# A change to a kernel

A Trainium2 kernel in raw Bass. Each change is traced through the code before it is run; then its result is given, and at the end why.

## The inputs

The reference program's inputs, by name, type and shape:

~~~text
L0_attn_x: float32 [16, 256, 128]
L0_attn_Wq: float32 [128, 128]
L0_attn_bq: float32 [128]
L0_attn_Wk: float32 [128, 128]
L0_attn_bk: float32 [128]
L0_attn_Wv: float32 [128, 128]
L0_attn_bv: float32 [128]
L0_attn_Wo: float32 [128, 128]
L0_attn_bo: float32 [128]
L0_ffn_norm1_w: float32 [128]
L0_ffn_norm2_w: float32 [128]
L0_ffn_wq: float32 [128, 128]
L0_ffn_wk: float32 [128, 128]
L0_ffn_wv: float32 [128, 128]
L0_ffn_wo: float32 [128, 128]
L0_ffn_router_w: float32 [128, 8]
L0_ffn_sh_gate: float32 [128, 256]
L0_ffn_sh_up: float32 [128, 256]
L0_ffn_sh_down: float32 [256, 128]
L0_ffn_e_gate: float32 [8, 128, 256]
L0_ffn_e_up: float32 [8, 128, 256]
L0_ffn_e_down: float32 [8, 256, 128]
L1_attn_W: float32 [400, 128]
L1_ffn_router_w: float32 [8, 128]
L1_ffn_router_b: float32 [8]
L1_ffn_experts_inter: float32 [7, 128, 512]
L1_ffn_experts_out: float32 [7, 512, 128]
~~~

## The kernel

This version passes the check below. Parts that the changes do not touch are left out, as marked.

~~~python
import functools
from collections import namedtuple
from contextlib import ExitStack
import concourse.bass as bass
from concourse import mybir
import numpy as np
F32 = mybir.dt.float32
F16 = mybir.dt.float16
BF16 = mybir.dt.bfloat16
I32 = mybir.dt.int32
U32 = mybir.dt.uint32
ALU = mybir.AluOpType
# ... lines 13 to 16 left out
NB, S, D = 16, 256, 128
NT = NB * S
NTILE = NT // P
TC = S // P
H, DH = 16, 8
# ... lines 22 to 80 left out
class Choice:
# ... lines 82 to 95 left out
    def step(self, dve, lk, cst, part, k):
        n = part.stop - part.start
# ... lines 98 to 101 left out
        logits, pr, ex, p2, sc = (x[:, part, :] for x in (self.logits, self.pr, self.ex, self.p2, self.sc))
        one, two, gap = self.one[:, part], self.two[:, part], self.gap[:, part]
        mask = self.mask[:, part, :]
        sel = [self.sel[:, c, part, :] for c in range(2)]
        m = [self.m[:, c, part] for c in range(2)]
# ... lines 107 to 113 left out
        elif k in (3, 9):
            lk(dve.tensor_reduce(two, sc, AX.X, ALU.max))
        elif k in (4, 10):
# ... lines 117 to 162 left out
SHIFT_LAST = 31
SPREAD = ((0, 3), (1, 2), (0, 2))
BANK_A = ("T", "QK", "V", "PR")
BANK_B = ("MXb", "OTb", "MXa", "YT", "OTa")
SOFT_AT = {"T": -43, "QK": -37, "V": -31, "PR": 46, "MXb": 2, "OTb": 29, "MXa": -8, "YT": 43, "OTa": 22}
# ... lines 168 to 171 left out
def soft_layers(nc, region, take, X, XB, cst, QK, Vx, weights, experts, split, down_w, arriving, loaded, w, cstb,
# ... lines 173 to 176 left out
    with ExitStack() as ctx:
# ... lines 178 to 191 left out
        half = sb("half", [P, 3, TC], F32)
# ... lines 193 to 253 left out
        def sync(sp, guests):
            def shift(t, a):
# ... lines 256 to 274 left out
            for t in STEPS:
                if has(t):
                    shift(t, 1)
                if has(t + 2):
                    spread(t + 2, (0,))
                if has(t + 1):
                    shift(t + 1, 0)
# ... lines 282 to 285 left out
                guests.get(t, nobody)()
        def gpsimd(pool, guests):
            pool.memset(half[:, 0:2, :], -0.5)
            pool.memset(half[:, 2, :], 0.5).then_inc(s_late, 1)
            pool.wait_ge(s_late, 1)
            def normalized(t):
                kind, b = t // NB, t % NB
                pool.wait_ge(s_ln, 5 * t + 5)
                used = slice(0, 1 + 2 * kind)
                pool.tensor_tensor(rs[:, used, :], ve[:, used, :], half[:, used, :], ALU.pow).then_inc(s_y, 1)
                pool.wait_ge(s_y, 2 * t + 1)
                reach(pool, full["T"], t)
                if kind == 1:
                    pool.tensor_tensor(ratio[:, b * TC:b * TC + TC], rs[:, 0, :], rs[:, 2, :], ALU.mult)
                for c in range(TC):
                    last = pool.tensor_scalar(y[:, c, :], rows_of(X, b)[c], mv[:, c, 0:1], rs[:, kind, c:c + 1],
                                              ALU.subtract, ALU.mult)
                last.then_inc(s_y, 1)
                if kind == 1:
# ... lines 305 to 312 left out
            def residual(b):
                pool.wait_ge(s_lp, 5 * b + 5)
                pool.tensor_tensor(prs[:], pve[:], half[:, 0, :], ALU.pow).then_inc(s_post, 1)
# ... lines 316 to 335 left out
            for t in STEPS:
                for u in range(NU):
# ... lines 338 to 347 left out
                    guests.get((t, u), nobody)()
# ... lines 349 to 361 left out
        def scalar(act, guests):
# ... lines 363 to 367 left out
            def turned_in(t):
                reach(act, full["T"], t + 1)
                reach(act, full["V"], t)
# ... lines 371 to 383 left out
            def values(t):
                reach(act, full["V"], t + 1)
# ... lines 386 to 388 left out
                wide = spaced("V", t)
# ... lines 390 to 393 left out
                last.then_inc(free["V"], 1)
# ... lines 395 to 408 left out
            for t in STEPS:
                for u in range(NU):
# ... lines 411 to 434 left out
                    guests.get((t, u), nobody)()
# ... lines 436 to 447 left out
        def take_out(dve, t):
            kind, b = t // NB, t % NB
            dve.wait_ge(full["PR"], t + 1)
            ps = spaced("PR", t)
            if kind == 0:
# ... lines 453 to 455 left out
            else:
# ... lines 457 to 459 left out
                reach(dve, free["V"], t + 1)
# ... lines 461 to 471 left out
        def vector(dve, guests):
            def moments(t):
                kind, b = t // NB, t % NB
                if kind == 1:
# ... lines 476 to 486 left out
                if kind == 1:
# ... lines 488 to 518 left out
            for t in STEPS:
                for u in range(NU):
# ... lines 521 to 534 left out
                    if u == 5 and has(t + 3):
                        moments(t + 3)
                    guests.get((t, u), nobody)()
# ... lines 538 to 564 left out
        def times_v(pe, t, g):
# ... lines 566 to 568 left out
            if g == 0:
                pe.wait_ge(free["V"], t + 1)
# ... lines 571 to 587 left out
        def tensor(pe, guests):
            def transposes(t):
# ... lines 590 to 592 left out
                guests.get(("T", t), nobody)()
# ... lines 594 to 606 left out
            def values(t):
                bank_free(pe, "V", t)
                for c in range(TC):
                    last = pe.matmul(spaced("V", t)[:, c, 0:D + NE * (t // NB)], yT[:, c * P:(c + 1) * P],
                                     weights[t // NB]["wv"][:], start=True, stop=True)
                last.then_inc(full["V"], 1)
# ... lines 613 to 619 left out
            def both_scores(t, u):
# ... lines 621 to 632 left out
                for k in range(2):
# ... lines 634 to 640 left out
                    for c in range(TC):
                        rows = slice(c * P, (c + 1) * P)
                        cols = slice(c * S, (c + 1) * S)
                        if has(t + 1):
                            part = slice(band, band + SHIFT_LAST)
                            scored = pe.matmul(score_ps[:, k, cols], QK[part, new, g, 0, rows], QK[part, new, g, 1, :],
                                               start=True, stop=True)
                        if has(t):
                            part = slice(other, other + 32)
                            turned = pe.matmul(st_ps[:, (NS * t + n) % 3, cols], QK[part, old, g, 1, rows],
                                               QK[part, old, g, 0, :], start=True, stop=True)
# ... lines 652 to 655 left out
            for t in STEPS:
                for u in range(NU):
# ... lines 658 to 684 left out
                    guests.get((t, u), nobody)()
        return Soft(sync, gpsimd, scalar, vector, tensor, drain_scalar, drain_vector, drain_tensor,
                    s_late, s_max, s_exp, s_os, s_down_w, free)
POWER_A = ("T", "QK", "V", "RT", "RL")
POWER_B = ("CS", "OT0", "OT2", "OT1")
POWER_AT = {"T": -14, "CS": -7, "QK": -13, "V": -10, "OT0": 14, "OT2": 13, "OT1": 15, "RT": 32, "RL": 33}
MULT_BY_DVE = ()
Power = namedtuple("Power", "sync spread spread_decays gpsimd scalar vector tensor guest_gpsimd guest_scalar guest_vector guest_tensor")
def power_layer(nc, low, weighted_in, top, take, X, cst, cstb, QK, Vx, w, Y, chosen, router, bias, yd, wi, wo, gated, dram):
# ... lines 694 to 696 left out
    UNITS = gated.UNITS
    with ExitStack() as ctx:
# ... lines 699 to 710 left out
        half = sb("half", [P, TC], F32)
# ... lines 712 to 770 left out
        s_tmp = sem("s_tmp")
# ... lines 772 to 793 left out
        def due(what, t, u):
            return [b for b in range(NB) if MOVED.get((what, b), divmod(NU * (b + 3) + AT[what], NU)) == (t, u)]
        def in_b(name, t):
            return name in POWER_B and (name, t) not in (("CS", 0), ("CS", 1))
# ... lines 798 to 801 left out
        def place_of(name, t):
            if name == "CS" and t < EARLY_CS:
# ... lines 804 to 849 left out
        def sync(sp):
            rows = yd.rearrange("(t p) d -> p t d", p=P)
            def store(t):
                sp.wait_ge(s_Y, t + 1)
                part = slice(t * TC, t * TC + TC)
                sp.dma_start(rows[:, part, 0:D], Y[:, part, :]).then_inc(s_stored, 16)
            for t in STEPS:
                if t == 2:
                    sp.wait_ge(gated.s_down, UNITS)
# ... lines 859 to 874 left out
        def fixed_rows(pool, k):
            if k == 0:
                pool.memset(half[:], -0.5).then_inc(s_zero, 1)
# ... lines 878 to 893 left out
        def guest_gpsimd(pool, what, t):
            if what == "fixed":
                fixed_rows(pool, t)
            elif what == "root":
# ... lines 898 to 900 left out
                pool.tensor_tensor(rs[:], ve[:], half[:], ALU.pow).then_inc(s_rs, 2)
            else:
                normalized(pool, t, int(what[-1]))
        def gpsimd(pool, guests):
            def normalized_out(t, c):
# ... lines 906 to 908 left out
                pool.tensor_scalar(tmp[:, c, :], yn[:, c, :], pmv[:, c, 0:1], prs[:, c:c + 1],
                                   ALU.subtract, ALU.mult).then_inc(s_tmp, 1)
            def residual(t):
                pool.wait_ge(s_tmp, 2 * t + 2)
                xt = X[:, t * TC:t * TC + TC, :]
                pool.tensor_tensor(xt, xt, tmp[:], ALU.add).then_inc(s_post, 1)
            for t in STEPS:
                for u in range(NU):
# ... lines 917 to 929 left out
                    guests.get((t, u), nobody)()
        def turned_in(act, t):
            reach(act, full["T"], t + 1)
            reach(act, full["V"], t)
# ... lines 934 to 938 left out
        def first_part(act, t):
            reach(act, full["CS"], t + 1)
            reach(act, s_m, 96 * t)
            act.activation(parts[:, 0, :], bank("CS", t)[0:H, 0:S], ACT.Copy).then_inc(s_part, 1)
        def guest_scalar(act, what, t):
            wide = bank("V").rearrange("p (c s) -> p c s", c=TC)
# ... lines 945 to 948 left out
            elif what == "V":
                act.wait_ge(full["V"], t + 1)
                act.activation(Vx[:, t, :, :, 0:DH], wide[:, :, 0:D].rearrange("p c (h d) -> p c h d", d=DH),
                               ACT.Copy).then_inc(s_ge, 2)
                act.activation(gx[:, t, :, :], wide[:, :, D:D + H], ACT.Copy).then_inc(free["V"], 1)
            elif what == "softplus":
                act.wait_ge(free["V"], EARLY_CS)
# ... lines 956 to 961 left out
            elif what == "CS":
                act.wait_ge(full["CS"], t + 1)
                act.activation(fac[:, t, :, :], bank("CS", t)[:, S:S + 2 * H].rearrange("p (a h) -> p a h", a=2),
# ... lines 965 to 969 left out
        def scalar(act, guests):
            def values(t):
                reach(act, full["V"], t + 1)
                reach(act, free["V"], t)
                wide = bank("V").rearrange("p (c s) -> p c s", c=TC)
# ... lines 975 to 978 left out
            def softplus(t):
# ... lines 980 to 989 left out
            def out_root(t):
                act.wait_ge(s_lp, 4 * t + 4)
                reach(act, s_tmp, 2 * t)
# ... lines 993 to 995 left out
            def factors(t):
                reach(act, full["CS"], t + 1)
                reach(act, s_yn, t - 2)
                act.activation(fac[:, t % 3, :, :], bank("CS")[:, S:S + 2 * H].rearrange("p (a h) -> p a h", a=2),
# ... lines 1000 to 1022 left out
            def square(n):
                act.wait_ge(s_abs, n + 1)
                reach(act, s_pv, (n - NW) // 2 + 1)
                if n == 5:
                    act.wait_ge(gated.s_up, UNITS)
# ... lines 1028 to 1034 left out
            for t in STEPS:
                for u in range(NU):
                    n = NU * t + u
                    if has(t):
                        act.wait_ge(s_decay, n + 1)
                        weighted(act, n - NE)
                        if n == 0:
                            act.wait_ge(gated.s_prod, UNITS)
# ... lines 1043 to 1059 left out
                    if u == 7 and has(t + 2):
                        softplus(t + 2)
# ... lines 1062 to 1071 left out
                    guests.get((t, u), nobody)()
        def moments(dve, t):
# ... lines 1074 to 1081 left out
            dve.tensor_tensor(HL[:, t % 3, 1:4:2, :], bank("QK").rearrange("p (a s) -> p a s", a=2),
                              HL[:, t % 3, 0:3:2, :], ALU.subtract).then_inc(free["QK"], 1)
        def decay_rows(dve, t):
            dve.wait_ge(s_part, t + 1)
            reach(dve, s_m, 96 * t)
            dve.tensor_tensor(rest[:], bank("CS", t)[0:H, 0:S], parts[:, 0, :], ALU.subtract).then_inc(free["CS"], 1)
            dve.wait_ge(free["CS"], t + 1)
# ... lines 1089 to 1091 left out
        def guest_vector(dve, what, t):
            if what == "moments":
                moments(dve, t)
# ... lines 1095 to 1098 left out
            elif what == "gates":
                dve.wait_ge(s_ge, 4 * EARLY_CS)
                reach(dve, full["CS"], t)
# ... lines 1102 to 1105 left out
        def vector(dve, guests):
            def log_gates(t):
                dve.wait_ge(s_ge, 4 * t + 4)
                reach(dve, full["CS"], t)
                x = bank("V").rearrange("p (c s) -> p c s", c=TC)[:, :, D:D + H]
                dve.scalar_tensor_tensor(lg[:], x, 0.0, ge[:], ALU.min, ALU.subtract).then_inc(free["V"], 1)
            def sums(t, g):
                if t == 0 and g == 0:
                    dve.wait_ge(gated.s_down, UNITS)
# ... lines 1115 to 1139 left out
            def normalize_early(t):
                dve.wait_ge(full["OT0"], t + 1)
                reach(dve, s_tmp, 2 * t)
# ... lines 1143 to 1168 left out
            def end_normalized():
                dve.wait_ge(s_prs, 2 * END + 2)
                dve.wait_ge(s_post, END)
                for c in range(TC):
                    dve.tensor_scalar(tmp[:, c, :], yn[:, c, :], pmv[:, c, 0:1], prs[:, c:c + 1],
                                      ALU.subtract, ALU.mult).then_inc(s_tmp, 1)
                dve.wait_ge(s_tmp, 2 * END + 2)
# ... lines 1176 to 1194 left out
            for t in STEPS:
                for u in range(NU):
                    n = NU * t + u
                    if has(t):
                        dve.wait_ge(s_S, n + 1)
                        reach(dve, s_sq, n - NA + 1)
                        if n == 3:
                            dve.wait_ge(gated.s_down, UNITS)
# ... lines 1203 to 1226 left out
                    if u == 2 and has(t + 3):
                        moments(dve, t + 3)
# ... lines 1229 to 1242 left out
                    for k in CHOOSE.get((t, u), ()):
                        choose(k)
                    guests.get((t, u), nobody)()
# ... lines 1246 to 1257 left out
        def values_in(pe, t):
            for c in range(TC):
                last = pe.matmul(bank("V")[:, c * S:c * S + D + H], yT[:, c * P:(c + 1) * P], w["wv"][:],
                                 start=True, stop=True)
            last.then_inc(full["V"], 1)
        def cumulate(pe, t):
            pe.wait_ge(s_lg if t < EARLY_CS else free["V"], t + 1)
            pe.matmul(bank("CS", t)[0:H, 0:S], lg[:, 0, :], cst[:, C_TRI:C_TRI + S], start=True, stop=False)
            pe.matmul(bank("CS", t)[0:H, P:S], lg[:, 1, :], cst[:, C_TRI:C_TRI + P], start=False, stop=True)
            heads = [lg[:, c, :].rearrange("p (j a k) -> p a j k", j=NJ, a=2) for c in range(TC)]
            pe.matmul(bank("CS", t)[:, S:S + H], cst[:, C_AFTER:C_AFTER + P], heads[0], start=True, stop=True)
            pe.matmul(bank("CS", t)[:, S + H:S + 2 * H], cst[:, C_TRI:C_TRI + P], heads[1], start=True, stop=True)\
              .then_inc(full["CS"], 1)
# ... lines 1271 to 1274 left out
        def guest_tensor(pe, name, t):
# ... lines 1276 to 1282 left out
            elif name == "V":
# ... lines 1284 to 1286 left out
        def tensor(pe, guests):
# ... lines 1288 to 1305 left out
            def decays(n):
                t, u = n // NU, n % NU
                if n < 2:
                    pe.wait_ge(gated.s_sg, UNITS - 1 + n)
# ... lines 1310 to 1315 left out
            def near_blocks(n):
# ... lines 1317 to 1321 left out
                if n < 2:
                    pe.wait_ge(gated.s_prod, UNITS)
                    pe.wait_ge(gated.s_lo, gated.TURNED)
                for k in range(2):
                    g = 2 * (u // NJ) + k
                    for c in range(TC):
                        rows = slice(c * P, (c + 1) * P)
                        o = (2 * k + c) * P
                        band = slice(32 * (u % NJ), 32 * (u % NJ) + 32)
                        decay = pe.matmul(decay_ps[:, n % 2, o:o + P], M[band, t % 2, g, 1, rows],
                                          M[band, t % 2, g, 0, rows], start=False, stop=(k == 1 and c == 1))
                        band = score_rows(u)
                        o += n % 2 * WU + near(n).start
                        pe.matmul(score_ps[:, o:o + P], QK[band, t % 3, g, 1, rows], QK[band, t % 3, g, 0, rows],
# ... lines 1336 to 1369 left out
            guests[-1, 7]()
            for t in STEPS:
                for u in range(NU):
# ... lines 1373 to 1378 left out
                    for name, place in POWER_AT.items():
                        b = t - place // NU
                        if u != place % NU or not has(b) or (name == "CS" and b < EARLY_CS):
# ... lines 1382 to 1390 left out
                        elif name == "V":
                            values_in(pe, b)
                        elif name == "CS":
# ... lines 1394 to 1408 left out
                    guests.get((t, u), nobody)()
# ... lines 1410 to 1422 left out
def load_weights(nc, region, take, cst, arriving, X, QK, Vx, w, weights, dram):
    with ExitStack() as ctx:
# ... lines 1425 to 1427 left out
        rows = region("rows", [P, len(names), D], F32)
        gates = region("gates", [H + NE, D], F32)
# ... lines 1430 to 1442 left out
        def sync(sp):
            for k, src in enumerate([dram["L0_attn_Wq"], dram["L0_attn_Wk"], dram["L0_attn_Wv"], dram["L0_attn_Wo"]]):
                sp.dma_start(rows[:, k, :], src).then_inc(s_rows, 16)
            xt = dram["L0_attn_x"].rearrange("b (c p) d -> p (b c) d", p=P)
            for k, (at, to) in enumerate(zip(arriving.CHUNKS, arriving.CHUNKS[1:])):
                sp.dma_start(X[:, at:to, :], xt[:, at:to, :]).then_inc(arriving.s_x[k], 16)
                if k == 0:
                    sp.dma_start(rows[:, 4:7, :], dram["L1_attn_W"][0:3 * D, :].rearrange("(a p) d -> p a d", a=3))\
# ... lines 1451 to 1458 left out
        def scalar(act):
            act.dma_start(cst[:], dram["constants"]).then_inc(s_rows, 16)
            act.dma_start(gates[0:H, :], dram["L1_attn_W"][3 * D:3 * D + H, :]).then_inc(s_rows, 16)
            act.dma_start(gates[H:H + NE, :], dram["L1_ffn_router_w"]).then_inc(s_rows, 16)
            for dst, name in ((weights[0]["bq"], "L0_attn_bq"), (weights[0]["bk"], "L0_attn_bk"), (bias_v, "L0_attn_bv")):
                act.dma_start(dst[:], dram[name].rearrange("(d a) -> d a", a=1)).then_inc(s_bias, 16)
            act.dma_start(bias_o[:], dram["L0_attn_bo"].rearrange("(a d) -> a d", a=1)).then_inc(s_bias, 16)
            act.dma_start(bias_r[:], dram["L1_ffn_router_b"].rearrange("(a e) -> a e", a=1)).then_inc(s_bias, 16)
            act.wait_ge(s_zero, 2)
            for k in range(3):
                act.dma_start(QK[SHIFT_LAST:P:32, k, :, 1, :], ones[:]).then_inc(s_one, 16)
# ... lines 1470 to 1475 left out
        def tensor(pe):
            pe.wait_ge(s_rows, 128)
            for k in range(len(names)):
                pe.transpose(turned[:, k, 0:P], rows[:, k, :], cst[:, 0:P]).then_inc(s_turned, 1)
            pe.transpose(turned[:, 7, 0:H + NE], gates[:], cst[0:H + NE, 0:H + NE]).then_inc(s_turned, 1)
# ... lines 1481 to 1487 left out
        def vector(dve):
            for k, name in enumerate(("wq", "wk", "wv", "wo")):
                dve.wait_ge(s_turned, k + 1)
                dve.tensor_copy(weights[0][name][:], turned[:, k, 0:P]).then_inc(s_set, 1)
            dve.wait_ge(s_turned, 8)
            dve.tensor_copy(weights[2]["wv"][:, 0:D], turned[:, 6, 0:P]).then_inc(s_set, 1)
            dve.wait_ge(s_bias, 80)
            dve.tensor_scalar(spread_v[:], cst[:, C_TRI + P:C_TRI + 2 * P], bias_v[:, 0:1], None, ALU.mult)\
               .then_inc(s_set, 1)
            dve.tensor_copy(weights[2]["wv"][:, D:D + H].rearrange("p (j a k) -> p a j k", j=NJ, a=2),
                            turned[:, 7, 0:H].rearrange("p (a j k) -> p a j k", j=NJ, a=2))
            dve.tensor_copy(w["router1"][:], turned[:, 7, H:H + NE]).then_inc(s_set, 1)
            for k, name in ((4, "wq"), (5, "wk")):
                for a in range(2):
                    dst = weights[2][name][:, 64 * a:64 * a + 64].rearrange("p (k j d) -> p j k d", k=2, j=NJ)
                    src = turned[:, k, 64 * a:64 * a + 64].rearrange("p (j k d) -> p j k d", k=2, j=NJ)
                    dve.tensor_copy(dst[:, 1:NJ, :, :], src[:, 0:NJ - 1, :, :])
                    last = dve.tensor_copy(dst[:, 0, :, :], src[:, NJ - 1, :, :])
                last.then_inc(s_set, 1)
            dve.wait_ge(s_turned, 9)
            dve.tensor_copy(weights[0]["bo"][:], turned[:, 0, 0:D]).then_inc(s_set, 1)
            dve.wait_ge(s_turned, 10)
            dve.tensor_copy(w["bias1"][:], turned[:, 1, 0:NE]).then_inc(s_set, 1)
# ... lines 1511 to 1526 left out
def route(nc, region, cst, chosen, idx_in, idx_out, pick, noop, yd, od):
    T, LATE, BY_ACT, TAIL = NTILE, slice(NTILE - 3 * TC, NTILE), 17, 8
    QUADS = (T - TAIL) // 4
    with ExitStack() as ctx:
# ... lines 1531 to 1559 left out
        part = sb("part", [P, 2, 2 * T], I32)
# ... lines 1561 to 1571 left out
        HALF, FOURTH = T, T // 2
        marks = {}
        @block.vector
        def _(dve):
# ... lines 1576 to 1588 left out
            lk(dve.tensor_scalar(part[:, 0, :], whole[:], 7, None, ALU.logical_shift_right),
               dve.tensor_scalar(part[:, 1, :], whole[:], P - 1, None, ALU.bitwise_and))
            lk(dve.tensor_copy(place[:], part[:]))
            lk(dve.tensor_scalar(away[:], place[:, 1, 0:BY_ACT], -1.0, None, ALU.mult))
            marks["away"] = lk.k
            for k in range(2):
                rows = slice(k * HALF, (k + 1) * HALF)
                lk(dve.tensor_tensor(in_tile[:, rows, :],
                                     cst[:, C_CODE:C_CODE + NSLOT].unsqueeze(1).to_broadcast([P, HALF, NSLOT]),
                                     place[:, 0, rows].unsqueeze(2).to_broadcast([P, HALF, NSLOT]), ALU.is_equal))
# ... lines 1599 to 1620 left out
        def _(pool):
# ... lines 1622 to 1634 left out
            for k in range(4):
                pool.wait_ge(s_v, marks["in_tile", k // 2])
                rows = slice(k * FOURTH, (k + 1) * FOURTH)
                pool.tensor_tensor(found[:, rows, 0, :], in_tile[:, rows, :],
# ... lines 1639 to 1664 left out
        def _(pe):
            count = ps[:, 0, 0:T * NE].rearrange("p (t e) -> p t e", e=NE)
            first = count[:, 0:T - TAIL, :].rearrange("p (q k) e -> p q k e", k=4)
# ... lines 1668 to 1672 left out
            for k in (1, 3):
                pe.matmul(first[:, :, k, :], ones[:], early[:, :, k - 1, :], start=False, stop=False)
            pe.wait_ge(s_made, 6)
            for k in (2, 3):
                pe.matmul(first[:, :, k, :], ones[:], pair[:, :, 0, :], start=False, stop=False)
# ... lines 1678 to 1703 left out
SLOTS = 256
Gated = namedtuple("Gated", "sync gpsimd scalar vector tensor soft_gpsimd soft_scalar soft_vector soft_tensor "
                   "tail_sync tail_gpsimd tail_scalar tail_vector tail_tensor zeroed scatter "
                   "UNITS SHARED SORTED TURNED EARLY s_rank ranked s_sg s_prod s_up s_down s_lo s_acc s_out s_sum stores")
def gated_layer(nc, big, small, temps, got_late, hTf, sg, prod, take, X, XB, cst, split, down_w, norm, lg, soft,
                tables, results):
    NBLK, TB, EX, FC = 8, 4, NE + 1, F0 // P
# ... lines 1711 to 1716 left out
    SHARED, SORTED = NB, sum(groups)
    UNITS = SHARED + SORTED
    EARLY = first_block[1] + 2
    PAIRS = ((0, 0), (0, 1), (1, 0))
    NSG, NPROD, RING, FRONT_RING = 3, 4, 4, 4
    MS_BY = 1.0 / D
    ORDER = []
    for h, run in enumerate(MOE_RUNS):
        begun = sum(MOE_RUNS[:h])
        ORDER += [("shared", i) for i in range(begun, begun + run)]
        if h < NPART:
            ORDER += [("sorted", s) for s in range(first_group[h], first_group[h + 1])]
    at_shared = [ORDER.index(("shared", i)) for i in range(SHARED)]
    at_sorted = [ORDER.index(("sorted", s)) for s in range(SORTED)]
    TURNING = [(kind, i if kind == "sorted" else i // 2) for kind, i in ORDER if kind == "sorted" or i % 2 == 0]
    TURNED = len(TURNING)
    def turn_of(n):
        kind, i = ORDER[n]
        return TURNING.index((kind, i if kind == "sorted" else i // 2))
    def turned_at(n):
        kind, i = ORDER[n]
        return turn_of(n) if kind == "sorted" or i % 2 == 0 else None
    with ExitStack() as ctx:
# ... lines 1740 to 1755 left out
        half = at(small, "half", [P, TB])
# ... lines 1757 to 1818 left out
        s_tmp = sem("s_tmp")
# ... lines 1820 to 1828 left out
        def released(eng, n):
            kind, i = ORDER[n]
            eng.wait_ge(s_acc if kind == "shared" else s_out, i + 1)
# ... lines 1832 to 1842 left out
        def scaled_rows(pool, b):
# ... lines 1844 to 1846 left out
            lk(pool.tensor_tensor(irs[:, b * TB:(b + 1) * TB], ms[:], half[:], ALU.pow))
# ... lines 1848 to 1850 left out
        def nothing_rows(pool):
            pool.memset(half[:], -0.5)
# ... lines 1853 to 1870 left out
            pool.indirect_dma_start(tables[h], bass.IndirectOffsetOnAxis(ap=idx[h][:, c, t:t + 1], axis=0),
                                    y[:, tiles[h].start + t, :], None).then_inc(s_sorted[h], 16)
        def gather(pool, b, k):
            h, c, i = part_of_block(b), k // TB, k % TB
            if k == 0:
                stores(pool, h)
                reach(pool, s_sum, 2 * (b - 1))
                if b == EARLY:
                    pool.wait_ge(s_down, UNITS)
            t = (b - first_block[h]) * TB + i
            pool.indirect_dma_start(results_of(b)[:, c, i, :], None, results[h],
                                    bass.IndirectOffsetOnAxis(ap=idx[h][:, c, t:t + 1], axis=0)).then_inc(arrival(b)[0], 16)
        def out_root(pool, b):
# ... lines 1884 to 1896 stand in the diff
                    if (b, k) in ROOTS:
                        out_root(pool, b - 1)
                    guests.get(("gather", b, k), nobody)()
            guests["end"]()
            out_root(pool, first_block[1] - 1)
            for b in range(first_block[1], EARLY):
                for k in range(2 * TB):
                    gather(pool, b, k)
                    if (b, k) in ROOTS:
                        out_root(pool, b - 1)
        def tail_gpsimd(pool, what, b, k=0):
            if what == "gather":
                gather(pool, b, k)
# ... lines 1910 to 1914 left out
        def halves_of(k):
            kind, i = TURNING[k]
            return hTf[:, i % FRONT_RING, :, :] if kind == "shared" else hTs[:, i % RING, :, :]
        def width_of(k):
            return TB * P if TURNING[k][0] == "shared" else SLOTS
        def last_reader(k):
            kind, i = TURNING[k]
            if kind == "sorted":
                return at_sorted[i - RING] if i >= RING else None
            return at_shared[2 * (i - FRONT_RING) + 1] if i >= FRONT_RING else None
        def turn(pe, k):
            kind, i = TURNING[k]
# ... lines 1927 to 1932 left out
            if kind == "shared":
                pe.wait_ge(s_y, ROWS_OF * (i + 1))
                rows = [y[:, i * TB + c, :] for c in range(TB)]
            else:
                pe.wait_ge(s_sin[i % RING], 16 * (i // RING + 1))
                rows = [sin[:, i % RING, c, :] for c in range(TC)]
            for c, row in enumerate(rows):
# ... lines 1940 to 1967 left out
        def expert(pe, n):
            kind, i = ORDER[n]
            if kind == "shared":
# ... lines 1971 to 1980 left out
        def down(pe, x):
# ... lines 1982 to 1988 left out
            e = owners.get(x, NE)
# ... lines 1990 to 1997 left out
        DOWNS = {4: (0, 1), 5: (2, 3)}
        COUNTING = 7
        def tensor(pe, guests):
            def hidden(n):
                kind, i = ORDER[n]
# ... lines 2003 to 2008 left out
                for weight, ps, full in ((gate_w, gate_ps, s_gate), (up_w, up_ps, s_up)):
                    if ps is up_ps:
                        reach(pe, s_prod, n - 1)
                    for c in range(FC):
                        for k, (lw, lh) in enumerate(PAIRS):
                            rows = halves_of(turn_of(n))[:, lh, :]
                            if kind == "shared":
                                rows = rows[:, i % 2 * SLOTS:(i % 2 + 1) * SLOTS]
                            last = pe.matmul(ps[:, n % 2, c * SLOTS:(c + 1) * SLOTS],
                                             weight[:, lw, columns(e, F0, c * P, P)], rows,
                                             start=(k == 0), stop=(k == 2))
                    last.then_inc(full, 1)
            for n in range(UNITS):
# ... lines 2022 to 2024 left out
                for x in DOWNS.get(n, (n - 2,) if n > 5 else ()):
                    down(pe, x)
                if n + 2 < UNITS and (turned_at(n + 2) or 0) >= 2:
# ... lines 2028 to 2030 left out
                guests.get(n, nobody)()
# ... lines 2032 to 2048 left out
        def tanh_of_logits(act, h):
            n = len(tiles[h])
            act.wait_ge(s_route, CHOSEN * (h + 1))
            act.wait_ge(s_rank, RANKED * NPART)
            reach(act, s_odds, ODDS_OF * h)
            act.activation(th[:, 0:n, :], pr[h][:], ACT.Tanh, scale=0.5).then_inc(s_tanh, 1)
        def tanh_of_spread(act, h):
            n = len(tiles[h])
            act.wait_ge(s_odds, ODDS_OF * h + 9)
            act.activation(two[:, 0:n], one[:, 0:n], ACT.Tanh, scale=0.5).then_inc(s_tanh, 1)
        def evacuate(act, x):
            s = ORDER[x][1]
            act.wait_ge(s_down, x + 1)
# ... lines 2062 to 2080 stand in the diff
                act.wait_ge(s_gate, n + 1)
                reach(act, s_prod, n - NSG + 1)
                act.activation(sg[:, n % NSG, :], gate_ps[:, n % 2, :], ACT.Silu, scale=1.0 / LIFT).then_inc(s_sg, 1)
            for n in range(UNITS):
                if n < 4:
                    soft.drain_scalar(act, n)
                for x in finished("sorted", n):
                    evacuate(act, x)
                gate(n)
                if n == 3:
                    squares(act, NBLK - 1)
                if n in TANH:
                    tanh_of_logits(act, TANH.index(n))
                if n in SPREAD_AT:
                    tanh_of_spread(act, SPREAD_AT.index(n))
                if n + 2 < UNITS and (turned_at(n + 2) or 0) >= 2:
                    high(act, turned_at(n + 2))
                guests.get(n, nobody)()
# ... lines 2099 to 2180 left out
        def weigh(dve, h, part):
# ... lines 2182 to 2185 left out
            if part == 0:
# ... lines 2187 to 2190 left out
            elif part == 1:
# ... lines 2192 to 2195 left out
            elif part == 2:
# ... lines 2197 to 2207 left out
        def add_shared(dve, x):
            i = ORDER[x][1]
            dve.wait_ge(s_down, x + 1)
            a = XB[:, TC * i:TC * i + TC, :].rearrange("p c d -> p (c d)")
            dve.scalar_tensor_tensor(a, down_ps[:, x % 2, 0:TC * D], 1.0 / LIFT, a, ALU.mult, ALU.add).then_inc(s_acc, 1)
# ... lines 2213 to 2233 left out
        def norm_added(dve, b):
            lk = Link(dve, s_l, LN_OF, b).skip_to(2 * TB + 2)
            dve.wait_ge(s_tmp, b + 1)
            xt = block_of(X, b)
            lk(dve.tensor_tensor(xt, xt, tmp[:], ALU.add))
        def tail_vector(dve, what, b):
            if what == "shared":
                add_shared(dve, b)
            elif what == "add0":
                add_chosen(dve, b, 0)
            elif what == "add1":
                add_chosen(dve, b, 1)
            elif what == "moments":
                norm_moments(dve, b)
            elif what == "shift":
                norm_shift(dve, b)
            else:
                norm_added(dve, b)
        CHOOSING, RANKING = (4, 5, 6, 10), (8, 8, 9, 10)
        WEIGHING = {13: (0, 0), 14: (0, 1), 15: (0, 2), 18: (0, 3), 21: (1, 0), 22: (1, 1), 23: (1, 2), 26: (1, 3)}
        def vector(dve, guests):
            def product(n):
                dve.wait_ge(s_sg, n + 1)
                dve.wait_ge(s_up, n + 1)
                reach(dve, s_down, n - NPROD + 1)
                dve.tensor_tensor(prod[:, n % NPROD, :], sg[:, n % NSG, :], up_ps[:, n % 2, :], ALU.mult).then_inc(s_prod, 1)
            for n in range(UNITS):
                if n < 4:
                    soft.drain_vector(dve, n)
# ... lines 2263 to 2268 stand in the diff
                    if n == place:
                        choose(dve, 1, stage)
                for stage, place in enumerate(RANKING):
                    if n == place:
                        rank(dve, 1, stage)
                if n in WEIGHING:
                    weigh(dve, *WEIGHING[n])
                guests.get(n, nobody)()
        def zeroed(pool, k):
            h, a, pairs = ZERO_PLAN[k]
            if k == 0:
                pool.wait_ge(soft.s_late, 7)
# ... lines 2281 to 2283 left out
        def load(sp, s):
# ... lines 2285 to 2289 left out
            rows = tables[h].rearrange("(g c p) d -> g p c d", c=TC, p=P)
            sp.dma_start(sin[:, s % RING, :, :], rows[j]).then_inc(s_sin[s % RING], 16)
        def store(sp, s):
            h, j = group(s)
            sp.wait_ge(s_out, s + 1)
            rows = results[h].rearrange("(g c p) d -> g p c d", c=TC, p=P)
            sp.dma_start(rows[j], ob[:, s % RING, :, :]).then_inc(s_stored[s % RING], 16)
# ... lines 2297 to 2300 left out
        def sync(sp, guests):
            for n in range(UNITS):
                for x in finished("sorted", n):
                    store(sp, ORDER[x][1])
# ... lines 2305 to 2307 left out
                guests.get(n, nobody)()
        def tail_sync(sp, x):
            store(sp, ORDER[x][1])
        return Gated(sync, gpsimd, scalar, vector, tensor, soft_gpsimd, soft_scalar, soft_vector, soft_tensor,
                     tail_sync, tail_gpsimd, tail_scalar, tail_vector, tail_tensor, zeroed, scatter,
                     UNITS, SHARED, SORTED, TURNED, EARLY, s_rank, RANKED * NPART, s_sg, s_prod, s_up, s_down, s_lo, s_acc,
# ... lines 2314 to 2318 left out
def capped_mixture(nc, region, idx_in, idx_out, pick, noop, xe, Y, X, cst, cstb, wi, wo, out, yd, od):
    NX, TB, FC, AHEAD = NE - 1, CAP // P, F1 // P, 5
    NBLK = NTILE // TB
    with ExitStack() as ctx:
# ... lines 2323 to 2365 left out
        def _(sp):
            sp.wait_ge(s_sent, 16 * TB * NX)
            rows = od[0:2 * NT, :].rearrange("(c t p) d -> c p t d", c=2, p=P)
            for n in range(NBLK):
                for c in range(2):
                    sp.dma_start(got[:, c, n * TB:(n + 1) * TB, :], rows[c, :, n * TB:(n + 1) * TB, :])\
# ... lines 2372 to 2378 left out
        def _(pool):
            pool.memset(eps[:], EPS_LN).then_inc(s_ready, 1)
            def gather(e):
# ... lines 2382 to 2392 left out
            def residual(n):
                pool.wait_ge(s_f, n + 1)
                part = slice(TB * n, TB * n + TB)
                pool.tensor_tensor(X[:, part, :], X[:, part, :], Y[:, part, :], ALU.add).then_inc(s_x, 1)
            for e in range(AHEAD):
                gather(e)
            for e in range(NX):
                scatter(e)
                if e + AHEAD < NX:
                    gather(e + AHEAD)
# ... lines 2403 to 2405 left out
        def _(pe):
# ... lines 2407 to 2421 left out
            def down(e):
                pe.wait_ge(s_hid, FC * (e + 1))
                for half in range(2):
                    if half == 0 and e >= 2:
                        pe.wait_ge(s_res, TB * (e - 1))
                    if half == 1 and e == NX - 1:
                        pe.wait_ge(s_res, TB * e)
                    for t in range(2 * half, 2 * half + 2):
# ... lines 2430 to 2444 left out
            def passed(n):
# ... lines 2446 to 2449 left out
                part = Y[:, TB * n:TB * n + TB, :].rearrange("p t d -> p (t d)")
                pe.matmul(ps[:, n, :], ident, part, start=True, stop=False)
            def gathered(n):
                pe.wait_ge(s_got[n], 32)
                for c in range(2):
                    part = got[:, c, TB * n:TB * n + TB, :].rearrange("p t d -> p (t d)")
                    last = pe.matmul(ps[:, n, :], ident, part, start=False, stop=(c == 1))
# ... lines 2457 to 2466 left out
        def _(act):
# ... lines 2468 to 2477 left out
            def root(n):
                part = slice(TB * n, TB * n + TB)
# ... lines 2480 to 2482 left out
                act.activation(lv[:], mv[:, part, 1], ACT.Ln, bias=eps[:, 0:1]).then_inc(s_rs, 1)
                act.wait_ge(s_rs, 2 * n + 1)
                act.activation(rs[:, part], lv[:], ACT.Exp, scale=-0.5).then_inc(s_rs, 1)
# ... lines 2486 to 2493 left out
            for n in range(NBLK):
                root(n)
# ... lines 2496 to 2499 left out
        def _(dve):
# ... lines 2501 to 2523 left out
            def shift(n):
                dve.wait_ge(s_rs, 2 * n + 2)
                part = slice(TB * n, TB * n + TB)
                dve.scalar_tensor_tensor(nm[:, part], mv[:, part, 0], -1.0, rs[:, part], ALU.mult, ALU.mult)\
                   .then_inc(s_nm, 1)
            for n in range(NBLK):
# ... lines 2530 to 2535 left out
                if n >= 1:
                    shift(n - 1)
            shift(NBLK - 1)
def build(nc, dram, out):
    with ExitStack() as ctx:
# ... lines 2541 to 2559 left out
        QK = sb("QK", [P, 3, NG, 2, S], F16)
        with ExitStack() as c1:
            take = semaphores(nc, c1)
            region = Region(nc, nc.sbuf_base, nc.sbuf_usable_end)
            first = region.at
# ... lines 2565 to 2583 left out
            over_split = Region(nc, first, front)
# ... lines 2585 to 2588 left out
            tables = [nc.dram_tensor(f"sorted{h}", [SLOTS * groups_of(h), D], F32).ap() for h in range(len(MOE_PARTS))]
            results = [nc.dram_tensor(f"mixed{h}", [SLOTS * groups_of(h), D], F32).ap() for h in range(len(MOE_PARTS))]
# ... lines 2591 to 2595 left out
            yd = nc.dram_tensor("tokens", [NT, D + 2], F32).ap()
            od = nc.dram_tensor("expert_outputs", [2 * NT + P, D], F32).ap()
# ... lines 2598 to 2612 left out
            def _(pool):
                def guest(what, t):
                    return lambda: power.guest_gpsimd(pool, what, t)
                def head(what, b):
                    return lambda: gated.soft_gpsimd(pool, what, b)
                def several(*calls):
                    return lambda: [call() for call in calls]
                def moved(some):
                    return lambda: [gated.scatter(pool, 0, k) for k in some]
                load.gpsimd(pool)
                heads = {(-3, 0): head("nothing", 0), (1, 7): head("tables", 0)}
                for k in range(ZERO_PIECES):
                    heads[2 + k // 2, 2 + k % 2 * 2] = functools.partial(gated.zeroed, pool, k)
                for b in range(7):
                    heads[19 + 2 * b, 3] = head("rows", b)
                count, c = 2 * 4 * MOE_PARTS[0], COUNTED
                places = [(c, 6), (c, 7), (c + 1, 0), (c + 1, 1), (c + 1, 2), (c + 1, 6), (c + 1, 7)]
                places += [(c + 2, u) for u in range(4)]
                places += [(t, u) for t in range(c + 2, SOFT_STEPS) for u in range(8) if (t, u) >= (c + 2, 6)]
                for k in range(count):
                    heads[places[k]] = several(moved((k,)), heads.get(places[k], nobody))
# ... lines 2634 to 2641 stand in the diff
                for n, (b, k) in enumerate((b, k) for b in LATE for k in range(8)):
                    tail[n // 2, (3, 7)[n % 2]] = functools.partial(gated.tail_gpsimd, pool, "gather", b, k)
                for b, t in zip(LATE, (4, 8)):
                    tail[t, 5] = functools.partial(gated.tail_gpsimd, pool, "root", b)
                power.gpsimd(pool, tail)
            @block.scalar
            def _(act):
                def guest(what, t):
                    return lambda: power.guest_scalar(act, what, t)
                def front(*turns):
                    return lambda: [gated.soft_scalar(act, "turn", k) for k in turns]
                def squares(b):
# ... lines 2654 to 2669 stand in the diff
            @block.vector
            def _(dve):
                def guest(what, t):
                    return lambda: power.guest_vector(dve, what, t)
                def head(what, *stages):
                    return lambda: [gated.soft_vector(dve, what, k) for k in stages]
                def tail(*calls):
                    return lambda: [gated.tail_vector(dve, what, b) for what, b in calls]
                def several(*calls):
                    return lambda: [call() for call in calls]
                heads = {(-3, 5): lambda: load.vector(dve), (-1, 6): lambda: load.route_vector(dve, 0),
                         (0, 0): lambda: load.route_vector(dve, 1), (last, 2): head("low", 0, 1)}
                heads.update({(COUNTED - 1, 1): head("choose", 0), (COUNTED - 1, 3): head("choose", 1),
                              (COUNTED - 1, 5): head("choose", 2), (COUNTED, 1): head("rank", 0),
# ... lines 2684 to 2699 stand in the diff
                         (1, 0): tail(("add1", 5)), (1, 1): tail(("added", 4)),
                         (1, 2): tail(("moments", 5)), (1, 6): tail(("shift", 5)), (2, 1): tail(("added", 5))}
                for b, t in zip(LATE, (4, 8)):
                    after.update({(t, 0): tail(("add0", b)), (t, 2): tail(("add1", b)), (t, 4): tail(("moments", b)),
                                  (t, 6): tail(("shift", b)), (t + 1, 0): tail(("added", b))})
                power.vector(dve, after)
            @block.tensor
            def _(pe):
                def guest(name, t):
                    return lambda: power.guest_tensor(pe, name, t)
                def head(what, *turns):
                    return lambda: [gated.soft_tensor(pe, what, k) for k in turns]
                load.tensor(pe)
# ... lines 2713 to 2716 left out
                gated.tensor(pe, {43: guest("T", 0), 45: guest("QK", 0), 47: guest("V", 0), 49: guest("T", 1),
                                  51: guest("QK", 1), 53: guest("V", 1), 56: guest("CS", 0), 58: guest("CS", 1)})
                power.tensor(pe, {(-1, 7): lambda: gated.tail_tensor(pe, gated.UNITS - 2),
                                  (0, 1): lambda: gated.tail_tensor(pe, gated.UNITS - 1)})
# ... lines 2721 to 2729 left out
def kernel(**inputs):
# ... lines 2731 to 2736 left out
    for name, a in list(inputs.items()) + [("constants", constant_table())]:
        a = _np.ascontiguousarray(a)
        arrays[f"in_{name}_dram"] = a
        dram[name] = nc.dram_tensor(f"in_{name}_dram", a.shape, _mybir.dt.from_np(a.dtype), kind="ExternalInput").ap()
    out = nc.dram_tensor("out_0_dram", (NB, S, D), _mybir.dt.float32, kind="ExternalOutput").ap()
# ... lines 2742 to 2744 left out
~~~

## The check

Each version is built for the chip and then run in the instruction-level simulator with its race detector on. The run must end, and the outputs must be finite and agree with the reference within bounds. A version can fail by a data race, a semaphore race, a deadlock, NaN or inf, wrong values, a read of memory that it has not written, or a refusal by the build. The simulator fills memory that was never written with NaN and refuses most reads of bytes that still belong to an earlier tile.

## Change 1, to the kernel above

~~~diff
--- before.py
+++ after.py
@@ -1884,13 +1884,13 @@
             pool.wait_ge(s_l, LN_OF * b + 2 * TB + 1)
             reach(pool, s_tmp, b)
             pool.tensor_tensor(rs[:], ve[:], half[:], ALU.pow).then_inc(s_rs, 1)
-        ROOTS = ((1, 4), (2, 6), (3, 6))
+        ROOTS = ((1, 3), (2, 6), (3, 7))
         def gpsimd(pool, guests):
             scaled_rows(pool, NBLK - 1)
+            for k in range(7):
+                guests["fixed", k]()
             for k in range(2 * len(tiles[1])):
                 scatter(pool, 1, k)
-            for k in range(7):
-                guests["fixed", k]()
             for b in range(first_block[1]):
                 for k in range(2 * TB):
                     gather(pool, b, k)
@@ -2062,19 +2062,24 @@
             reach(act, s_stored[s % RING], 16 * (s // RING))
             act.activation(ob[:, s % RING, :, :].rearrange("p c d -> p (c d)"), down_ps[:, x % 2, 0:TC * D], ACT.Copy)\
                .then_inc(s_out, 1)
-        def norm_rows(act, b):
+        def norm_rows(act, b, some=range(TB)):
             act.wait_ge(s_l, LN_OF * b + 2 * TB + 2)
-            for c in range(TB):
+            for c in some:
                 last = act.activation(tmp[:, c, :], XB[:, b * TB + c, :], ACT.Identity, bias=nm[:, c:c + 1],
                                       scale=rs[:, c:c + 1])
-            last.then_inc(s_tmp, 1)
+            if some.stop == TB:
+                last.then_inc(s_tmp, 1)
         def tail_scalar(act, what, x):
             if what == "evacuate":
                 evacuate(act, x)
+            elif what == "first":
+                norm_rows(act, x, range(0, 2))
+            elif what == "second":
+                norm_rows(act, x, range(2, TB))
             else:
                 norm_rows(act, x)
         def finished(kind, n):
-            return [x for x in ({5: (0, 1), 6: (2, 3)}.get(n, (n - 3,) if n > 6 else ())) if ORDER[x][0] == kind]
+            return [n - 3] if n > 6 and ORDER[n - 3][0] == kind else []
         TANH, SPREAD_AT = (11, 19), (16, 24)
         def scalar(act, guests):
             def gate(n):
@@ -2263,6 +2268,8 @@
                 for x in finished("shared", n):
                     add_shared(dve, x)
                 product(n)
+                for x in DOWNS.get(n, ()):
+                    add_shared(dve, x)
                 if n + 2 < UNITS and (turned_at(n + 2) or 0) >= 2:
                     low(dve, turned_at(n + 2))
                 for stage, place in enumerate(CHOOSING):
@@ -2634,8 +2641,7 @@
                 soft.gpsimd(pool, heads)
                 gated.gpsimd(pool, {**{("fixed", k): guest("fixed", k) for k in range(7)},
                                     ("gather", 2, 2): several(guest("root", 0), guest("norm0", 0), guest("norm1", 0)),
-                                    ("gather", 2, 7): guest("root", 1),
-                                    ("gather", 3, 1): several(guest("norm0", 1), guest("norm1", 1)),
+                                    ("gather", 3, 2): several(guest("root", 1), guest("norm0", 1), guest("norm1", 1)),
                                     "end": several(guest("root", 2), guest("norm0", 2), guest("norm1", 2))})
                 tail = {(0, 5): functools.partial(gated.tail_gpsimd, pool, "root", 4),
                         (1, 4): functools.partial(gated.tail_gpsimd, pool, "root", 5)}
@@ -2654,16 +2660,19 @@
                     return lambda: gated.soft_scalar(act, "squares", b)
                 def rows(b):
                     return lambda: gated.tail_scalar(act, "rows", b)
+                def half(part, b):
+                    return lambda: gated.tail_scalar(act, part, b)
                 def several(*calls):
                     return lambda: [call() for call in calls]
                 load.scalar(act)
                 heads = {(19 + 2 * b, 1): squares(b) for b in range(7)}
                 heads[last, 1] = several(front(0, 1), heads[last, 1])
                 soft.scalar(act, heads)
-                gated.scalar(act, {39: rows(0), 45: rows(1), 49: rows(2), 44: guest("T", 0), 46: guest("QK", 0),
-                                   48: guest("V", 0), 50: guest("T", 1), 52: guest("QK", 1),
-                                   54: several(guest("V", 1), guest("softplus", 0)), 56: guest("CS", 0),
-                                   57: rows(3), 59: guest("CS", 1)})
+                gated.scalar(act, {37: half("first", 0), 38: half("second", 0), 44: guest("T", 0), 45: half("first", 1),
+                                   46: several(half("second", 1), guest("QK", 0)), 48: guest("V", 0), 50: guest("T", 1),
+                                   52: guest("QK", 1), 53: half("first", 2),
+                                   54: several(guest("V", 1), guest("softplus", 0)), 55: half("second", 2),
+                                   56: guest("CS", 0), 58: half("first", 3), 59: guest("CS", 1), 60: half("second", 3)})
                 after = {(0, 0): guest("factors", 0), (1, 0): rows(4), (1, 7): rows(5)}
                 after.update({(t, 7): rows(b) for b, t in zip(LATE, (4, 8))})
                 power.scalar(act, after)
@@ -2684,16 +2693,17 @@
                               (COUNTED, 2): head("rank", 1), (COUNTED, 4): head("rank", 2),
                               (COUNTED, 5): several(head("rank", 3), head("choose", 3))})
                 soft.vector(dve, heads)
-                gated.vector(dve, {36: tail(("add0", 0)), 37: tail(("add1", 0), ("moments", 0)), 39: tail(("shift", 0)),
-                                   40: several(tail(("added", 0)), guest("moments", 0)), 41: tail(("add0", 1)),
-                                   42: tail(("add1", 1), ("moments", 1)), 43: guest("moments", 1), 44: tail(("shift", 1)),
-                                   45: tail(("added", 1)), 46: several(guest("QK", 0), guest("moments", 2)),
-                                   47: tail(("add0", 2)), 48: tail(("add1", 2), ("moments", 2)), 49: tail(("shift", 2)),
-                                   50: tail(("added", 2)), 51: tail(("add0", 3)), 52: guest("QK", 1),
-                                   53: tail(("add1", 3), ("moments", 3)), 55: guest("gates", 0), 56: tail(("shift", 3)),
-                                   57: several(guest("rows", 0), guest("gates", 1)),
-                                   58: tail(("added", 3)), 59: guest("rows", 1),
-                                   61: tail(("shared", gated.UNITS - 3))})
+                gated.vector(dve, {33: tail(("add0", 0)), 34: tail(("add1", 0)), 35: tail(("moments", 0)),
+                                   36: tail(("shift", 0)), 39: tail(("added", 0)), 40: guest("moments", 0),
+                                   41: tail(("add0", 1)), 42: tail(("add1", 1)), 43: tail(("moments", 1)),
+                                   44: tail(("shift", 1)), 45: guest("moments", 1), 46: guest("QK", 0),
+                                   47: tail(("added", 1)), 48: guest("moments", 2), 49: tail(("add0", 2)),
+                                   50: tail(("add1", 2)), 51: tail(("moments", 2)), 52: guest("QK", 1),
+                                   53: tail(("shift", 2), ("add0", 3)), 54: tail(("add1", 3)),
+                                   55: several(guest("gates", 0), tail(("added", 2))), 56: tail(("moments", 3)),
+                                   57: several(guest("rows", 0), guest("gates", 1), tail(("shift", 3))),
+                                   59: guest("rows", 1),
+                                   61: tail(("added", 3), ("shared", gated.UNITS - 3))})
                 after = {(0, 0): tail(("shared", gated.UNITS - 2)), (0, 1): tail(("add0", 4)),
                          (0, 2): tail(("shared", gated.UNITS - 1)), (0, 3): tail(("add1", 4)),
                          (0, 4): tail(("moments", 4)), (0, 7): tail(("add0", 5), ("shift", 4)),
~~~

### Trace

1. The diff, hunk by hunk.
- H1: `ROOTS` moves `out_root(0)` to after gather (1,3) and `out_root(2)` to after gather (3,7). The seven `fixed` guests move ahead of `scatter(pool, 1, k)`. Touches `s_l`, `s_tmp`, `s_rs`, `rs`, `ve`, the power `half`, `s_zero`.
- H2: `norm_rows` is split into c = 0..1 and c = 2..3, and only the second half increments `s_tmp`. `finished` drops the entries for n = 5, 6. Touches `tmp`, `nm`, `rs`, `s_acc`, `s_out`.
- H3: `add_shared` for `DOWNS` runs after `product(n)`. Touches `down_ps`, `XB`, `s_down`, `s_acc`.
- H4: the power guest `root 1` moves from gather (2,7) to (3,2), together with `norm0/1`.
- H5: ScalarE places for the row halves.
- H6: VectorE places for the tail stages and the power `moments`.

2. H2 and H3, `add_shared`. Before: x = 0, 1 at n = 5 and x = 2, 3 at n = 6, ahead of `product`. After: x = 0, 1 after `product(4)` and x = 2, 3 after `product(5)`; n = 6 has none. The order stays 0, 1, 2, 3, so `s_acc` counts as before. Are units 0..3 all shared? `MOE_RUNS` is left out. If one were sorted, its `evacuate` and `store` would vanish; nothing printed shows that.
Can this block? `add_shared(0)` has `dve.wait_ge(s_down, x + 1)`. TensorE issues `down(0)`, `down(1)` at n = 4 from `DOWNS = {4: (0, 1), 5: (2, 3)}`, before its n = 5 work. Its later needs are `s_prod` and `low(turned_at(6))`, which VectorE issues after the adds. The matching `turn` at n = 4 follows the downs in TensorE's loop body. `down(2)` at n = 5 reuses `down_ps[:, 0]` and needs `s_acc` ≥ 1, now given at n = 4. `product(4)` has `reach(dve, s_down, n - NPROD + 1)` = 1, so `down(0)` already preceded it. No cycle. The waits in `down` are left out.

3. H2, the split. `range(0, 2).stop` = 2 ≠ TB = 4, so no increment; `range(2, TB).stop` = 4 increments once. `s_tmp` still counts one per block, and `norm_added` waits for `b + 1`. The increment sits on the last activation, as in the unsplit loop. The Trainium skill, PSUM — Partial Sum Buffer, states that the ScalarE queue is strict FIFO and that an engine-attached increment fires on completion. Counts hold.

4. `tmp` reuse: is `half("first", b+1)` ordered after `added(b)` has read `tmp`? `norm_rows` waits `s_l ≥ LN_OF*b + 2*TB + 2`, the increment of `shift(b)`, one above the `2*TB+1` that `out_root` waits for. VectorE order: added 0 at 39, shift 1 at 44; added 1 at 47, shift 2 at 53; added 2 at 55, shift 3 at 57; added 3 at 61, shift 4 at (0,4..7). Each `added(b)` precedes `moments(b+1)` (43, 51, 56, (0,4)), so the links on `s_l` come in count order: 39<43, 47<51, 55<56, 61<(0,4). Closed by the `s_l` wait.

5. `rs`, `nm` reuse. `out_root(b)` has `reach(pool, s_tmp, b)`, which now comes from `second(b-1)`, so `rs` is not rewritten between the halves. `shift(b)` writes `nm` after `added(b-1)`, which waited on `s_tmp ≥ b`. Both close.

6. Cycles between ScalarE and VectorE per unit. `gate(n)` has `reach(act, s_prod, n - NSG + 1)` = n−2; `product(n)` waits `s_sg ≥ n+1`. A guest at ScalarE unit a that waits on VectorE unit v needs v ≤ a, since `product(a+1)` needs `gate(a+1)`.
- first 0 at 37 needs shift 0 at 36; first 1 at 45 needs 44; first 2 at 53 needs 53; first 3 at 58 needs 57. All satisfy v ≤ a; at 53, `gate(53)` is issued before the guest.
- In the other direction, added 0 at 39 needs second at 38; added 1 at 47 needs 46; added 2 at 55 needs 55; added 3 at 61 needs 60. At ScalarE unit 55, `gate(55)` needs `s_prod ≥ 53`, met at VectorE 52. No cycle.

7. GpSimd order, with `first_block[1]` taken as 4 (roots 4, 5 sit in the tail and EARLY = `first_block[1] + 2`): gathers b0; (1,0..3), out_root 0, (1,4..7); (2,0..2), power root 0, (2,3..6), out_root 1, (2,7); (3,0..2), power root 1, (3,3..7), out_root 2; end: power root 2; out_root 3.
- out_root 0 needs moments 0 (35); add0/add1 of block 0 need only b0 gathers.
- gather (2,0) has `reach(pool, s_sum, 2 * (b - 1))` = 2, add1 0 at 34.
- Power root 0 needs power moments 0 (40); add0 1 at 41 needs b1 gathers, already issued.
- out_root 1 needs moments 1 (43) and second 0 (38); shift 1 at 44 follows.
- Power root 1 needs power moments 1 (45); its norms feed TensorE `T 1` at 49, and they wait on `T 0` at 43 at most.
- add0 2 at 49 needs (2,7), issued earlier.
- out_root 2 needs moments 2 (51) and second 1 (46); shift 2 at 53 follows; add0 3 comes after it and the b3 gathers precede out_root 2.
- Power root 2 needs power moments 2 (48); out_root 3 needs moments 3 (56), second 2 (55); shift 3 at 57.

8. Power moments 2 at VectorE 48 overwrites `ve` and the moments that root 1 and norm 1 read. Its waits are left out (lines 1074 to 1081). If it waits on norm 1, can norm 1 be reached by then? The GpSimd path to it needs (3,0) with `s_sum ≥ 4` (add1 1 at 42), `stores`, out_root 1 (43) and power moments 1 (45), all before 48. Norm 1 may need `full["T"] ≥ 1` from TensorE 43. Reachable; the relative order moments → root → norm → next moments is unchanged. The order on GpSimd stays root 0, norms 0, root 1, norms 1.

9. H1, `fixed` before the scatters. `fixed_rows(0)` writes `half` in the power layer's region, with `s_zero`. Do those bytes still belong to an earlier user? Previously these writes followed the scatters and whatever waits those hold, such as the rank results. Now only `scaled_rows(pool, NBLK - 1)` precedes them. The bodies for k = 1..6 (lines 878 to 893) and the region placement are left out, so neither a race nor its closure can be shown from printed lines. If they wait on soft-layer drains, those are issued at n < 4, before `RANKING` at 8..10, so no cycle arises.

10. H2 on the other engines: `finished("sorted", 5/6)` for ScalarE and the sync queue now returns empty, the same as before when units 0..3 are shared. H5's local `half` function shadows nothing used in the printed scalar block. No new memory and no new operand types.

11. Weighing. No printed line gives a certain fault. Possible faults, in order: a data race from the earlier `fixed` writes on aliased SBUF (step 9), then an unseen wait in `moments` or `down` forming a cycle (steps 2, 8). The riskiest printed new access is the first-half write of `tmp` at ScalarE 53 and 58, closed by `act.wait_ge(s_l, LN_OF * b + 2 * TB + 2)` with `added(b-1)` ahead of `moments(b)`. The version is expected to pass.

Verdict before the run: it passes the check (chance of passing: 66 in 100).

### Result

The version passed the check.

## Why change 1 passed

A near version deadlocked:

~~~text
DeadlockException: Deadlock detected!
simulate(): machine quiescent with 27 timeline(s) still parked — deadlock:
  Core 0: DVE waits for an instruction of its own.
  Core 0: DVE is stuck at I-10299 (BNStatsAggregate, kernel.py:2234): gs_l (Sem189) is 36 and must be >= 37. 
~~~

From that version to this one:

~~~diff
--- before.py
+++ after.py
@@ -2671,7 +2671,7 @@
                 gated.scalar(act, {37: half("first", 0), 38: half("second", 0), 44: guest("T", 0), 45: half("first", 1),
                                    46: several(half("second", 1), guest("QK", 0)), 48: guest("V", 0), 50: guest("T", 1),
-                                   52: guest("QK", 1), 54: several(guest("V", 1), guest("softplus", 0)),
-                                   55: half("first", 2), 56: guest("CS", 0), 57: half("second", 2), 59: guest("CS", 1),
-                                   60: half("first", 3), 61: half("second", 3)})
+                                   52: guest("QK", 1), 53: half("first", 2),
+                                   54: several(guest("V", 1), guest("softplus", 0)), 55: half("second", 2),
+                                   56: guest("CS", 0), 58: half("first", 3), 59: guest("CS", 1), 60: half("second", 3)})
                 after = {(0, 0): guest("factors", 0), (1, 0): rows(4), (1, 7): rows(5)}
                 after.update({(t, 7): rows(b) for b, t in zip(LATE, (4, 8))})
@@ -2700,10 +2700,10 @@
                                    47: tail(("added", 1)), 48: guest("moments", 2), 49: tail(("add0", 2)),
                                    50: tail(("add1", 2)), 51: tail(("moments", 2)), 52: guest("QK", 1),
-                                   53: tail(("shift", 2)), 54: tail(("add0", 3)),
-                                   55: several(guest("gates", 0), tail(("add1", 3))), 56: tail(("moments", 3)),
-                                   57: several(guest("rows", 0), guest("gates", 1)),
-                                   58: tail(("added", 2), ("shift", 3)), 59: guest("rows", 1),
-                                   61: tail(("shared", gated.UNITS - 3))})
-                after = {(0, 0): tail(("shared", gated.UNITS - 2), ("added", 3)), (0, 1): tail(("add0", 4)),
+                                   53: tail(("shift", 2), ("add0", 3)), 54: tail(("add1", 3)),
+                                   55: several(guest("gates", 0), tail(("added", 2))), 56: tail(("moments", 3)),
+                                   57: several(guest("rows", 0), guest("gates", 1), tail(("shift", 3))),
+                                   59: guest("rows", 1),
+                                   61: tail(("added", 3), ("shared", gated.UNITS - 3))})
+                after = {(0, 0): tail(("shared", gated.UNITS - 2)), (0, 1): tail(("add0", 4)),
                          (0, 2): tail(("shared", gated.UNITS - 1)), (0, 3): tail(("add1", 4)),
                          (0, 4): tail(("moments", 4)), (0, 7): tail(("add0", 5), ("shift", 4)),
~~~

The easiest place to break was the order of the tail stages on VectorE. The stages `moments`, `shift` and `added` share one counter, `s_l`, and `Link(dve, s_l, LN_OF, b).skip_to(2 * TB + 2)` gives each block a fixed range of counts. The rule comes from the code and the message: `added(b)` supplies a count of block b, so VectorE must issue it before `moments(b+1)`.

The near version issued `("moments", 3)` at 56 and `("added", 2)` at 58. The message shows VectorE stuck at I-10299, a BNStatsAggregate, likely in `moments` of block 3, with `gs_l` at 36 and needing 37: one short. The missing increment belongs to `added(2)`, which stands later in the same queue, hence "DVE waits for an instruction of its own".

This version has `55: several(guest("gates", 0), tail(("added", 2)))` ahead of `56: tail(("moments", 3))`. The other blocks follow suit: 39<43, 47<51, 61<(0, 4). `added(2)` has `dve.wait_ge(s_tmp, b + 1)` = 3, which this version supplies with `55: half("second", 2)` on ScalarE; the near version had it at 57. `added(2)` at 55 with the second half left at 57 was not run; `gate(57)` needs only `s_prod` ≥ 55, which `product(54)` gives before VectorE reaches that wait, so this count alone would not block it. A simulator pass settles nothing about the chip.

The trace in hindsight. Step 4 decided it: it checked that each `added(b)` precedes `moments(b+1)`, with 55<56 being exactly the pair the near version broke. Step 6 holds at "`gate(55)` needs `s_prod ≥ 53`, met at VectorE 52": the guest follows `gate(55)`, and `reach(act, s_prod, n - NSG + 1)` gives 55−3+1 = 53, reached by `product(52)`, so that count stands; Step 7 guessed `first_block[1]` = 4; steps 2, 8 and 9 rested on left-out lines (`MOE_RUNS`, waits in `down`, power `moments`, `fixed_rows`). The pass settles those doubts for the simulator: no race from the earlier `fixed` writes, no cycle, no lost `evacuate`.

To carry over. When stages that share one counted semaphore with fixed per-block ranges are moved between slots of one engine's queue, check that the last increment of block b is issued before the first linked wait of block b+1, and that the other engine's signal which that last stage waits for can arrive by then.
